# A change to a kernel

A Trainium2 kernel in raw Bass. Each change is traced through the code before it is run; then its result is given, and at the end why.

## The inputs

The reference program's inputs, by name, type and shape:

~~~text
x: float32 [6250, 256]
src: int32 [200000]
dst: int32 [200000]
edge_weight: float32 [200000]
L0_gnn_weight: float32 [256, 256]
L0_gnn_bias: float32 [256]
L0_mix_Wq: float32 [256, 256]
L0_mix_bq: float32 [256]
L0_mix_Wk: float32 [256, 256]
L0_mix_bk: float32 [256]
L0_mix_Wv: float32 [256, 256]
L0_mix_bv: float32 [256]
L0_mix_Wo: float32 [256, 256]
L0_mix_bo: float32 [256]
L0_mix_W1: float32 [256, 1024]
L0_mix_b1: float32 [1024]
L0_mix_W2: float32 [1024, 256]
L0_mix_b2: float32 [256]
L0_mix_ln1_g: float32 [256]
L0_mix_ln1_b: float32 [256]
L0_mix_ln2_g: float32 [256]
L0_mix_ln2_b: float32 [256]
L0_ffn_gamma: float32 [256]
L0_ffn_beta: float32 [256]
L0_ffn_Wr: float32 [256, 8]
L0_ffn_br: float32 [8]
L0_ffn_W1: float32 [8, 256, 512]
L0_ffn_b1: float32 [8, 512]
L0_ffn_W2: float32 [8, 512, 256]
L0_ffn_b2: float32 [8, 256]
~~~

## The kernel

This version passes the check below. Parts that the changes do not touch are left out, as marked.

~~~python
import concourse.bass as bass
from concourse import mybir
from contextlib import ExitStack
F32 = mybir.dt.float32
BF16 = mybir.dt.bfloat16
F16 = mybir.dt.float16
F32R = mybir.dt.float32r
I32 = mybir.dt.int32
I16 = mybir.dt.int16
U32 = mybir.dt.uint32
ALU = mybir.AluOpType
ACT = mybir.ActivationFunctionType
AX = mybir.AxisListType.X
ds = bass.ds
P = 128
N = 6250
NE = 200000
# ... lines 18 to 36 left out
STREAMS = 2
# ... lines 38 to 46 left out
NF = 4
RECW = NF
# ... lines 49 to 57 left out
ROOM = STREAMS * (RUN - 1)
HALF = 8
UNITS = HALF // 2
NG = (NE + NB * (ROOM + P - 1)) // P
STEPS_G = -(-NG // HALF)
NG = STEPS_G * HALF
ROWS = 4
HOTS = 3
AHEAD_HOT = HOTS - 1
AHEAD_LOW = AHEAD_HOT + 1
WIN = 8
NWIN = -(-STEPS_G // WIN)
NPART = 4
WT = WIN * HALF
FIRST = 2 * HALF
NSLOT = NG * P
assert NG % NPART == 0 and NG // NPART <= 512
ZERO_DMAS = 14
assert NSLOT * RECW % (P * ZERO_DMAS) == 0
ZW0 = NSLOT * RECW // (P * ZERO_DMAS)
DUMP = 2048
# ... lines 79 to 115 left out
def wait(eng, sem, value, passed=None):
# ... lines 117 to 121 left out
    def __init__(self, eng, sem, passed=None):
        self.eng, self.sem, self.base, self.off, self.k, self.passed = eng, sem, 0, 0, 0, passed
# ... lines 124 to 159 left out
def program(nc, x, src, dst, edge_weight, gnn_w, gnn_b, Wq, bq, Wk, bk, Wv, bv, Wo, bo,
            W1, b1, W2, b2, ln1_g, ln1_b, ln2_g, ln2_b, gamma, beta, Wr, br, eW1, eb1, eW2, eb2, out):
    support = nc.dram_tensor("support", (NB * P, D), F32).ap()
    slots = nc.dram_tensor("slots", (NSLOT + STREAMS * DUMP, RECW), BF16).ap()
# ... lines 164 to 167 left out
    with ctx:
        def sem(name):
            return ctx.enter_context(nc.semaphore(name))
        def alloc(stack, name, shape, dt=F32):
            return stack.enter_context(nc.sbuf_tensor(name, shape, dt))
        ident = alloc(ctx, "ident", [P, P])
# ... lines 174 to 177 left out
        ps = [ctx.enter_context(nc.psum_tensor(f"ps{i}", [P, 512], F32)) for i in range(8)]
        early = ExitStack()
# ... lines 180 to 210 left out
        before = alloc(sorting, "before", [P, DUP, DUP, CH], BF16)
        fresh = alloc(sorting, "fresh", [P, CH, NB + 1])
        k16 = alloc(sorting, "k16", [P, 2])
        zeros = alloc(sorting, "zeros", [P, ZEROS], BF16)
# ... lines 215 to 217 left out
        ea = alloc(raw, "ea", [P, ECP])
        eb = alloc(raw, "eb", [P, ECP])
        ec = alloc(raw, "ec", [P, ECP])
        ed = alloc(raw, "ed", [P, ECP])
        ee = alloc(raw, "ee", [P, ECP])
        raw.close()
        marks = alloc(sorting, "marks", [P, JT, MROWS, CH], F16)
        piece = alloc(sorting, "piece", [P, JT, P, CH], BF16)
        spread = alloc(sorting, "spread", [P, JT, RUN, NF, CH], BF16)
        place = alloc(sorting, "place", [P, JT, RUN, CH], BF16)
        same = alloc(sorting, "same", [P, DUP, DUP, CH], BF16)
        rec = [alloc(sorting, f"rec{k}", [P, CH, RUN, RECW], BF16) for k in range(2)]
        onehot = [alloc(sorting, f"onehot{k}", [P, JT, NB, CH], BF16) for k in range(2)]
        st_pos = [alloc(sorting, f"st_pos{k}", [P, CH], I32) for k in range(2)]
        tot = alloc(sorting, "tot", [P, STREAMS, NB])
        gcount = alloc(sorting, "gcount", [P, NB])
        gint = alloc(sorting, "gint", [P, NB], I32)
        runs = alloc(sorting, "runs", [P, STREAMS, NB + 1])
        runs_i = alloc(sorting, "runs_i", [P, 3, STREAMS, NB + 1], I32)
        runs_h = alloc(sorting, "runs_h", [P, 2, STREAMS, NB + 1], F16)
        nrun = alloc(sorting, "nrun", [P, CH, NB + 1], F32)
        first = alloc(sorting, "first", [P, CH, NB + 1])
        shift = alloc(sorting, "shift", [P, CH, NB + 1])
        reach = alloc(sorting, "reach", [P, CH, NB + 1])
        top_shift = [alloc(sorting, f"top_shift{k}", [P, CH]) for k in range(2)]
        rank = alloc(sorting, "rank", [P, NB, CH], F16)
        pos = alloc(sorting, "pos", [P, BATCH])
        low_b = alloc(sorting, "low_b", [P, BATCH], BF16)
        high_b = alloc(sorting, "high_b", [P, BATCH], BF16)
        xin = alloc(sorting, "xin", [P, GB, D])
        xn1 = alloc(sorting, "xn1", [P, GB, D])
        xnT1 = alloc(sorting, "xnT1", [P, KC, GB * P])
        shift1 = alloc(sorting, "shift1", [P, GB])
        total = alloc(sorting, "total", [P, 2, GB])
        less_mean = alloc(sorting, "less_mean", [P, GB])
        sup_sb = alloc(sorting, "sup_sb", [P, GB, D])
        tally = alloc(sorting, "tally", [P, NQ * CH, NB], F16)
        flags = alloc(sorting, "flags", [P, KEPT, JT * NB * CH], BF16)
# ... lines 256 to 262 stand in the diff
        t_w = [alloc(early, f"t_w{a}", [P, WT]) for a in range(2)]
        rows = [alloc(early, f"rows{h}", [P, HALF, D]) for h in range(ROWS)]
        hot = [alloc(early, f"hot{h}", [P, HALF, P]) for h in range(HOTS)]
        is_low = [alloc(early, f"is_low{h}", [P, P, HALF], BF16) for h in range(2)]
        iota_x = alloc(early, "iota_x", [P, P, HALF], BF16)
        nought = alloc(early, "nought", [P, 2 * (P + 4)])
        apart = alloc(early, "apart", [P, 432 - E * HC])
        xa = alloc(early, "xa", [P, GB, D])
        xf = alloc(early, "xf", [P, GB, D])
        xn = alloc(early, "xn", [P, GB, D])
        xb2 = alloc(early, "xb2", [P, GB, D])
        xnT = alloc(early, "xnT", [P, KC, GB * P])
        qneg = alloc(early, "qneg", [P, KC, GB * P])
        qphi = alloc(early, "qphi", [P, KC, GB * P])
        attnT = xnT
        tmp = qneg[:, :, :].rearrange("p c n -> p (c n)").rearrange("p (t d) -> p t d", d=D)
        fin = alloc(early, "fin", [P, GB, D])
        h1 = alloc(early, "h1", [P, GB, D])
        hT = xnT
        uT = alloc(early, "uT", [P, FC, GB * P])
        iota_g = uT[:, 0:4, :].rearrange("p a n -> p (a n)")[:, 0:NG]
        gflags = uT[:, 4:8, :].rearrange("p a n -> p (a n)")[:, 0:NG]
        kraw, kneg, krelu, kphi = tmp[:, 0:2, :], tmp[:, 2:4, :], fin[:, 0:2, :], fin[:, 2:4, :]
        vaug = h1[:, :, :].rearrange("p t d -> p (t d)")[:, 0:2 * KC * (P + 4)].rearrange("p (a c e) -> p a c e", a=2, c=KC)
        R = alloc(early, "R", [P, NB + 1, D])
        early.close()
        late = ExitStack()
        work = alloc(late, "work", [P, 5, GB * D])
        lrow_b = alloc(late, "lrow_b", [P, 2, D])
        router_f = alloc(late, "router_f", [P, KC, E])
        br_b = alloc(late, "br_b", [P, E])
        tri_l = alloc(late, "tri_l", [P, P])
        tok_all = alloc(late, "tok_all", [P, NB], I32)
        part_col = alloc(late, "part_col", [P, 1])
        first_row = alloc(late, "first_row", [P, E])
        empty = alloc(late, "empty", [P, 2, ZW])
        zx = [alloc(late, f"zx{r}", [P, GB, ZW]) for r in range(ZB)]
        zT = alloc(late, "zT", [P, KC, GB * P])
        lstats = alloc(late, "lstats", [P, GB, 6])
# ... lines 302 to 311 left out
        run = alloc(late, "run", [P, GB + 1, E])
# ... lines 313 to 315 left out
        pos_r = [alloc(late, f"pos_r{r}", [P, TOPK, GB], I32) for r in range(ZB)]
        tail_f = alloc(late, "tail_f", [P, E])
        tail_i = alloc(late, "tail_i", [P, E], I32)
        filled_i = alloc(late, "filled_i", [P, E], I32)
        tiles_i = alloc(late, "tiles_i", [P, E], I32)
# ... lines 321 to 328 left out
        expert_i = alloc(late, "expert_i", [P, TURNS], I32)
        row_i = alloc(late, "row_i", [P, TURNS], I32)
# ... lines 331 to 357 left out
        z_ready = sem("z_ready")
# ... lines 359 to 386 left out
        sup_stored = sem("sup_stored")
# ... lines 388 to 395 left out
        conv_done = sem("conv_done")
# ... lines 397 to 403 left out
        carried = sem("carried")
        r_zero = sem("r_zero")
# ... lines 406 to 420 left out
        trh_done = sem("trh_done")
        trhc_done = sem("trhc_done")
        ff1_done = sem("ff1_done")
        relu_done = sem("relu_done")
        ff2_done = sem("ff2_done")
        fin_read = sem("fin_read")
        var2_done = sem("var2_done")
        std2_done = sem("std2_done")
        mix_done = sem("mix_done")
        resid_stored = sem("resid_stored")
        late_in = sem("late_in")
        v_done = sem("v_done")
        var_t = sem("var_t")
        std_t = sem("std_t")
        z_done = sem("z_done")
        zt_done = sem("zt_done")
        ztc_done = sem("ztc_done")
        logit_done = sem("logit_done")
        gap_done = sem("gap_done")
        exp_done = sem("exp_done")
        mask_done = sem("mask_done")
        rank_done = sem("rank_done")
        place_done = sem("place_done")
        const_l = sem("const_l")
        bias_in = sem("bias_in")
        cols_in = sem("cols_in")
        weights_in = sem("weights_in")
        picked = sem("picked")
        ztt_done = sem("ztt_done")
        w1_done = sem("w1_done")
        empty_in = sem("empty_in")
        tail_done = sem("tail_done")
        tail_sent = sem("tail_sent")
        map_done = sem("map_done")
        tz_done = sem("tz_done")
        up_done = sem("up_done")
        gelu_done = sem("gelu_done")
        down_done = sem("down_done")
# ... lines 459 to 466 stand in the diff
        v_stored = [sem(f"v_stored{k}") for k in range(3)]
        z_sent = [sem(f"z_sent{k}") for k in range(ZB)]
        zt_in = [sem(f"zt_in{k}") for k in range(RING)]
        MIXW_DMAS = 18
        LATE_DMAS = 4
        SCAT_ALL = NQ * CH // STREAMS * 16
        STORES = 16 * (FULL + 1)
        EARLY = (3, 4, 6, 7)
        LATER = (5, 0, 1, 2)
        def flagged(q, k, kept):
            if kept:
                return flags[:, ds(q, 1), :].rearrange("p a (j b c) -> p (a j) b c", b=NB, c=CH)
            return onehot[k][:, :, :, :]
        def converted(s):
            return 1 if s * HALF < FIRST else s // WIN + 2
        def blocks(g):
            return GB if g < FULL else 1
        def stores_before(g, k):
            return 16 * len(range(k, g + 1, 3))
        def sends_before(g, k):
            return sum(16 * TOPK * blocks(n) for n in range(k, g + 1, ZB))
        def needed(k):
            return k + LEAD - 2 if k < STEPS else FULL
        block = ctx.enter_context(nc.Block())
        @block.sync
        def _(sp):
            split = P * EDGE_COLS
            sp.wait_ge(e_ready, 1)
            for buf, a, done in ((eb[:, :].bitcast(I32), src, src_in), (ea[:, :].bitcast(I32), dst, edges_in),
                                 (ec[:, :], edge_weight, edges_in)):
                sp.dma_start(buf[:, 0:EDGE_COLS], a[0:split].rearrange("(p j) -> p j", p=P)).then_inc(done, 16)
                with nc.allow_non_contiguous_dma(reason="the edges left over, one a partition"):
                    sp.dma_start(buf[0:TAILE, EDGE_COLS:EDGE_COLS + 1], a[split:NE].rearrange("(p j) -> p j", j=1)).then_inc(done, 16)
            def load_x(to, g, nb, done):
                if nb == GB:
                    sp.dma_start(to[:, :, :], x[ds(g * (GB * P), GB * P), :].rearrange("(t p) d -> p t d", p=P)).then_inc(done, 16)
                else:
                    sp.dma_start(to[0:LASTN, 0, :], x[FULL * GB * P:N, :]).then_inc(done, 16)
            load_x(xin, 0, GB, x_in)
            for w, a in ((wg_sb[:, :, :], gnn_w), (wkv_sb[:, :, 0:D], Wk), (wkv_sb[:, :, D:2 * D], Wv),
                         (wq_sb[:, :, :], Wq), (wo_sb[:, :, :], Wo), (w1_sb[:, :, :], W1), (w2_sb[:, :, :], W2)):
                sp.dma_start(w, a.rearrange("(c p) n -> p c n", p=P)).then_inc(mixw_in, 16)
            for n, a in enumerate((bo, b2, ln1_g, ln1_b, ln2_g, ln2_b, gnn_b)):
                sp.dma_start(row_b[:, n, :], a.partition_broadcast(P)).then_inc(mixw_in, 16)
            sp.dma_start(bkv_b[:, 0:D], bk.partition_broadcast(P)).then_inc(mixw_in, 16)
            sp.dma_start(bkv_b[:, D:2 * D], bv.partition_broadcast(P)).then_inc(mixw_in, 16)
            with nc.allow_non_contiguous_dma(reason="bias columns, a few kilobytes"):
                sp.dma_start(bq_col[:, :], bq.rearrange("(c p) -> p c", p=P)).then_inc(mixw_in, 16)
                sp.dma_start(b1_col[:, :], b1.rearrange("(c p) -> p c", p=P)).then_inc(mixw_in, 16)
            with sp.Fori(1, FULL) as g:
                sp.wait_ge(xn_done, g)
                load_x(xin, g, GB, x_in)
            sp.wait_ge(xn_done, FULL)
            load_x(xin, FULL, 1, x_in)
            sp.wait_ge(op_done, KEPT)
            sp.wait_ge(oh_read, NQ + KEPT)
            sp.wait_ge(z_ready, 1)
            sp.dma_start(R[:, :, :].rearrange("p a d -> p (a d)").bitcast(BF16).rearrange("p (a w) -> p a w", w=ZEROS),
                         zeros[:, None, :].to_broadcast([P, (NB + 1) * D * 2 // ZEROS, ZEROS])).then_inc(r_zero, 16)
# ... lines 526 to 539 stand in the diff
            load_x(xf, 0, GB, xf_in)
            with nc.allow_non_contiguous_dma(reason="bias columns, a few kilobytes"):
                for e in range(E):
                    sp.dma_start(b1_cols[:, e, :], eb1[e, :].rearrange("(f p) -> p f", p=P)).then_inc(cols_in, 16)
            def load_rows(to, a, g, done):
                row = g * (GB * P)
                sp.dma_start(to[:, 0:blocks(g), :], a[row:row + blocks(g) * P, :].rearrange("(t p) d -> p t d", p=P)).then_inc(done, 16)
            def load_expert(e):
                for n, (w, chunks) in enumerate(((eW1, KC), (eW2, HC))):
                    sp.dma_start(w_all[:, e, n, :].rearrange("p (c n) -> p c n", c=chunks),
                                 w[e, :, :].rearrange("(c p) n -> p c n", p=P)).then_inc(weights_in, 16)
            def first_tail_loads():
                sp.wait_ge(ff2_done, FULL + 1)
                sp.wait_ge(xnb_stored, STORES)
                sp.wait_ge(resid_stored, 16 * FULL)
                for g in range(3):
                    if g < 2:
                        load_rows(xb[g], xnb, g, xb_in[g])
                    load_rows(y[g], resid, g, y_in[g])
                for k, a in enumerate((gamma, beta)):
                    sp.dma_start(lrow_b[:, k, :], a.partition_broadcast(P)).then_inc(late_in, 16)
                sp.dma_start(br_b[:, :], br.partition_broadcast(P)).then_inc(late_in, 16)
                sp.dma_start(router_f[:, :, :], Wr.rearrange("(c p) n -> p c n", p=P)).then_inc(late_in, 16)
                for e in EARLY:
                    load_expert(e)
            def store_resid(g):
                row = g * (GB * P)
                sp.wait_ge(mix_done, g + 1)
                sp.dma_start(resid[row:row + blocks(g) * P, :].rearrange("(t p) d -> p t d", p=P),
                             fin[:, 0:blocks(g), :]).then_inc(resid_stored, 16)
            for s in range(STEPS_G + 2):
                for b in kv_at(s):
                    g = b // GB + 1
                    if b % GB == 0 and g <= FULL:
                        sp.wait_ge(kxn_done, g)
                        load_x(xa, g, blocks(g), xa_in)
                    if b % GB == 0 and g == FULL + 1:
                        sp.wait_ge(kxn_done, g)
                        load_x(xa, 0, GB, xa_in)
                if s % WIN == 2 and s // WIN + 2 < NWIN:
                    load_slots(s // WIN + 2)
# ... lines 581 to 613 left out
            sp.wait_ge(carried, NG)
# ... lines 615 to 650 left out
        def _(pool):
# ... lines 652 to 658 left out
            pool.iota(blank[:, :, :].rearrange("p t c -> p (t c)").bitcast(I16).rearrange("p (t c) -> p t c", c=RECW)[:, :, RECW - 1],
                      [[1, ZW0 // RECW]], base=0, channel_multiplier=0).then_inc(z_ready, 1)
# ... lines 661 to 671 left out
            pool.affine_select(out=ident[:, :], in_=ones[:, :], compare_op=ALU.is_equal, fill=0.0, base=0,
# ... lines 673 to 681 left out
            for s in range(STREAMS):
                pool.memset(runs[:, s, NB:NB + 1], float(NSLOT + s * DUMP))
# ... lines 684 to 689 left out
            def scatter(q, k):
                wait_apart(pool, idx_done, q + 1, pool_passed)
                for c in range(CH):
# ... lines 693 to 697 left out
                    pool.indirect_dma_start(
                        out=slots, out_offset=bass.IndirectOffsetOnAxis(ap=st_pos[k][0:KP, c:c + 1], axis=0),
# ... lines 700 to 708 left out
            pool.iota(iota_x[:, :, :], [[1, P], [0, HALF]], base=0, channel_multiplier=0, allow_small_or_imprecise_dtypes=True)
            pool.iota(iota_g, [[1, NG]], base=0, channel_multiplier=0, allow_small_or_imprecise_dtypes=True).then_inc(iota_done, 1)
            for s in range(STEPS_G):
                a, h = s // WIN % 2, s % ROWS
                if s % WIN == 0 or s * HALF == FIRST:
                    pool.wait_ge(dst_done, converted(s))
                for j in range(HALF):
                    if j % 2 == 0 and s >= ROWS:
                        pool.wait_ge(summed, (s - ROWS) * UNITS + j // 2 + 1)
                    col = s % WIN * HALF + j
# ... lines 719 to 725 left out
            for t in range(2):
                pool.iota(empty[:, t, TOK:TOK + 1].bitcast(I32), [[0, 1]], base=NB * P + t, channel_multiplier=2)
# ... lines 728 to 745 left out
            def add_pair(i):
# ... lines 747 to 754 left out
                for t in range(width(i)):
                    pool.indirect_dma_start(
                        out=out, out_offset=bass.IndirectOffsetOnAxis(ap=zt[i % RING][:, t, TOK:TOK + 1].bitcast(I32), axis=0),
# ... lines 758 to 777 left out
        def _(pe):
# ... lines 779 to 804 left out
            pe.matmul(ps[6][0:NB, 0:1], lhsT=gspan[:, 0, :], rhs=ident[:, 0:1], start=True, stop=True).then_inc(gcol_done, 1)
            def transposes(nb, source, banks, done):
                for c in range(KC):
                    for j in range(nb):
                        last = pe.transpose(ps[banks[c]][:, j * P:(j + 1) * P], source[:, j, c * P:(c + 1) * P], ident[:, :])
# ... lines 810 to 843 left out
                    half, o = c // (CH // 2), c % (CH // 2) * (RUN * NF)
                    if o == 0 and not (isinstance(q, int) and q == 0):
                        pe.wait_ge(rec_done, q * 2 + (half - 1))
                    for j in range(JT):
                        last = pe.matmul(ps[2 + half][:, o:o + RUN * NF], lhsT=piece[:, j, :, c], rhs=spread[:, j, :, :, c],
                                         start=(j == 0), stop=(j == JT - 1))
                    if c % (CH // 2) == CH // 2 - 1:
                        last.then_inc(sorted_, 1)
            def products(i, j):
                if j == 0:
                    pe.wait_ge(trc_done, i + 1)
                if j >= 2 or not (isinstance(i, int) and i == 0):
                    pe.wait_ge(sup_read, i * GB + (j - 1))
                for c in range(KC):
                    last = pe.matmul(ps[5 + j % 2][:, 0:D], lhsT=xnT1[:, c, j * P:(j + 1) * P], rhs=wg_sb[:, c, :],
                                     start=(c == 0), stop=(c == KC - 1))
                last.then_inc(sup_done, 1)
            def turn(i, nb):
                pe.wait_ge(xn_done, i + 1)
                if not (isinstance(i, int) and i == 0):
                    pe.wait_ge(trc_done, i)
                transposes(nb, xn1, (4, 7), tr_done)
            def pair(i, nb, nxt, kept):
                ranks(i * 2 + 1, 1, kept >= 1)
                if nb > 1:
                    products(i, 1)
                    products(i, 2)
                    products(i, 3)
                sort(i * 2, 0)
                if nb or nxt:
                    ranks(i * 2 + 2, 0, kept == 2)
                if nxt:
                    turn(i + 1, nxt)
                sort(i * 2 + 1, 1, (0,))
                if nxt:
                    products(i + 1, 0)
                sort(i * 2 + 1, 1, (1,))
            pe.wait_ge(mixw_in, 16 * MIXW_DMAS)
            ranks(0, 0, True)
# ... lines 883 to 888 stand in the diff
                last = pe.matmul(ps[k][:, 0:w], lhsT=ones[0:NB, :], rhs=gflags[0:NB, k * w:(k + 1) * w], start=True, stop=True)
# ... lines 890 to 899 stand in the diff
                        last = pe.matmul(ps[q][:, t * D:(t + 1) * D], lhsT=hot[o][:, q * 2 + t, :], rhs=rows[h][:, q * 2 + t, :],
                                         start=True, stop=True)
                    last.then_inc(summed, 1)
            def turn_keys(g):
                pe.wait_ge(kxn_done, g + 1)
                if g:
                    pe.wait_ge(ktrc_done, g)
                transposes(blocks(g), xn, (4, 5), ktr_done)
            def key_value(b):
                g, j = b // GB, b % GB
                pe.wait_ge(ktrc_done, g + 1)
                if b:
                    pe.wait_ge(kraw_done, b)
                    pe.wait_ge(v_read, b)
                for c in range(KC):
                    last = pe.matmul(ps[6][:, :], lhsT=xnT[:, c, j * P:(j + 1) * P], rhs=wkv_sb[:, c, :],
                                     start=(c == 0), stop=(c == KC - 1))
                last.then_inc(kv_done, 1)
            def accumulate(b):
                n = P if b < NB - 1 else LASTN
                pe.wait_ge(kphi_done, b + 1)
                for c in range(KC):
                    last = pe.matmul(ps[7][:, c * (P + 4):c * (P + 4) + P + 1], lhsT=kphi[0:n, b % 2, c * P:(c + 1) * P],
                                     rhs=vaug[0:n, b % 2, c, 0:P + 1], start=False, stop=False, skip_group_check=True)
                last.then_inc(acc_done, 1)
            def query(n, nb):
                T = nb * P
                pe.wait_ge(trc2_done, n + 1)
                for hh in range(KC):
                    for c in range(KC):
                        last = pe.matmul(ps[4 + hh][:, 0:T], lhsT=wq_sb[:, c, hh * P:(hh + 1) * P], rhs=xnT[:, c, 0:T],
                                         start=(c == 0), stop=(c == KC - 1))
                last.then_inc(q_done, 1)
            def attention(n, nb, prev):
                T = nb * P
                pe.wait_ge(qphi_done, n + 1)
                if n == 0:
                    pe.wait_ge(kvbd_done, 1)
                if prev:
                    pe.wait_ge(fin_read, n)
                for hh in range(KC):
                    pe.matmul(ps[6 + hh][:, 0:T], lhsT=kvbd[:, hh, :], rhs=qphi[:, hh, 0:T], start=True, stop=True)
                    last = pe.matmul(ps[4 + hh][:, 0:T], lhsT=ksel[:, hh, :], rhs=qphi[:, hh, 0:T], start=True, stop=True)
                last.then_inc(att_done, 1)
            def projected(n, nb):
                pe.wait_ge(attn_done, n + 1)
                for j in range(nb):
                    for c in range(KC):
                        last = pe.matmul(ps[4 + j // 2][:, (j % 2) * D:(j % 2 + 1) * D], lhsT=attnT[:, c, j * P:(j + 1) * P],
                                         rhs=wo_sb[:, c, :], start=(c == 0), stop=(c == KC - 1))
                last.then_inc(wo_done, 1)
            def hidden(n, nb, chunks):
                T = nb * P
                if 0 in chunks:
                    pe.wait_ge(trhc_done, n + 1)
                for f in chunks:
                    if f >= 2:
                        pe.wait_ge(relu_done, n * FC + (f - 1))
                    for c in range(KC):
                        last = pe.matmul(ps[4 + f % 2][:, 0:T], lhsT=w1_sb[:, c, f * P:(f + 1) * P], rhs=hT[:, c, 0:T],
                                         start=(c == 0), stop=(c == KC - 1))
                    last.then_inc(ff1_done, 1)
            def contracted(n, j, nb):
                if j == 0:
                    pe.wait_ge(relu_done, n * FC + FC)
                for f in range(FC):
                    last = pe.matmul(ps[6 + j // 2][:, (j % 2) * D:(j % 2 + 1) * D], lhsT=uT[:, f, j * P:(j + 1) * P],
                                     rhs=w2_sb[:, f, :], start=(f == 0), stop=(f == FC - 1))
                if j == nb - 1:
# ... lines 969 to 974 stand in the diff
                    key_value(b)
                    if b % GB == GB - 1:
                        turn_keys(b // GB + 1)
                    if b:
                        accumulate(b - 1)
                if s == KV_LAST + 1:
                    accumulate(NB - 1)
                    pe.matmul(ps[7][:, 0:2 * (P + 4)], lhsT=ones[:, :], rhs=nought[:, 0:2 * (P + 4)],
                              start=False, stop=True).then_inc(kvacc_done, 1)
                for g in range(FULL + 1):
                    l, nb = local(g, s), blocks(g)
                    if l == 9 or l == 10:
                        hidden(g, nb, range((l - 9) * 4, (l - 8) * 4))
                    if l == 11:
                        for j in range(min(2, nb)):
                            contracted(g, j, nb)
                    if l == 12:
                        for j in range(2, nb):
                            contracted(g, j, nb)
                    if l == -1:
                        pe.wait_ge(xn2_done, g + 1)
                        if g:
                            pe.wait_ge(relu_done, g * FC)
                        else:
                            pe.wait_ge(ktrc_done, FULL + 1)
                        transposes(nb, xn, (4, 5), tr2_done)
                    if l == 0:
                        query(g, nb)
                    if l == 2:
                        attention(g, nb, g)
                    if l == 5:
                        projected(g, nb)
                    if l == 8:
                        pe.wait_ge(h1_done, g + 1)
                        transposes(nb, h1, (6, 7), trh_done)
            def turned(g, nb):
                pe.wait_ge(z_done, g + 1)
                for c in range(KC):
                    for j in range(nb):
                        last = pe.transpose(ps[4 + c][:, j * P:(j + 1) * P], zx[g % ZB][:, j, c * P:(c + 1) * P], ident[:, :])
# ... lines 1015 to 1041 left out
            def tz(i):
                pe.wait_ge(zt_in[i % RING], 16 * (i // RING + 1))
                pe.wait_ge(ztt_done, i)
                for c in range(KC):
                    for t in range(width(i)):
                        last = pe.transpose(ps[0][:, c * PT + t * P:c * PT + (t + 1) * P], zt[i % RING][:, t, c * P:(c + 1) * P], ident[:, :])
# ... lines 1048 to 1093 left out
        def _(act):
            act.wait_ge(z_ready, 2)
            for k in range(ZERO_DMAS):
                act.dma_start(slots[0:NSLOT, :].rearrange("(p a t) c -> a p (t c)", p=P, a=ZERO_DMAS)[k, :, :],
                              blank[:, :, :].rearrange("p t c -> p (t c)")).then_inc(slots_zero, 16)
            def split_fields(f):
# ... lines 1100 to 1102 left out
                else:
                    number = (eb, ea)[f - 2][:, :].bitcast(I32).rearrange("p (n c) -> p n c", c=CH)
# ... lines 1105 to 1203 left out
            def weigh_edges(s):
                a, h, o = s // WIN % 2, s % 2, s % HOTS
                act.wait_ge(is_low_done, s + 1)
                act.wait_ge(conv_done, converted(s))
                if s >= HOTS:
                    act.wait_ge(summed, (s - HOTS + 1) * UNITS)
                for k in range(HALF):
                    col = s % WIN * HALF + k
# ... lines 1212 to 1322 left out
        def _(dve):
            seq = Chain(dve, dve_seq, dve_passed)
            srci, dsti, shifted = [e[:, :].bitcast(I32) for e in (eb, ea, ed)]
# ... lines 1326 to 1341 left out
            weight, bits = ec[:, :].bitcast(I32), ee[:, :].bitcast(I32)
# ... lines 1343 to 1432 left out
                    last = dve.bn_stats(out=stats[:, j, :], in_=source[:, j, :])
                seq(last, apart=True)
                for j in range(nb):
                    last = dve.bn_aggr(out=m[:, j, :], in_=stats[:, j, :])
                last.then_inc(done, 1)
            def normalise(i, nb):
                dve.wait_ge(std_done, i + 1)
                seq(dve.reciprocal(out=frs[:, 0:nb], in_=frs[:, 0:nb]))
                dve.tensor_copy(out=mv[:, ds(i * GB, nb), 0], in_=fmv[:, 0:nb, 0])
                dve.tensor_copy(out=rstd[:, ds(i * GB, nb)], in_=frs[:, 0:nb])
                dve.scalar_tensor_tensor(out=shift1[:, 0:nb], in0=fmv[:, 0:nb, 0], scalar=-1.0, in1=frs[:, 0:nb],
                                         op0=ALU.mult, op1=ALU.mult).then_inc(scale_done, 1)
            def pair(i, nb, nxt, kept):
                if not kept:
                    flag(i * 2 + 1, 1, i * 2 + (NQ + 1))
                locate(i * 2, 0)
                position(i * 2, 0, kept)
                spread_out(i * 2, 0)
                if (nb or nxt) and kept < 2:
                    flag(i * 2 + 2, 0, i * 2 + (NQ + 2))
                locate(i * 2 + 1, 1)
                if nxt:
                    normalise(i + 1, nxt)
                position(i * 2 + 1, 1, kept)
                spread_out(i * 2 + 1, 1)
            dve.wait_ge(mixw_in, 16 * MIXW_DMAS)
            normalise(0, GB)
            dve.wait_ge(tallied, NQ)
            over_sort(dve, seq, SORT_SEQ, pair)
            def close_keys():
                dve.wait_ge(kvacc_done, 1)
                for c in range(KC):
                    o = c * (P + 4)
                    seq(dve.tensor_copy(out=ksum[:, c:c + 1], in_=ps[7][:, o + P:o + P + 1]))
                    seq(dve.scalar_tensor_tensor(out=kvbd[:, c, :], in0=bkv_b[:, D + c * P:D + (c + 1) * P], scalar=ksum[:, c:c + 1],
                                                 in1=ps[7][:, o:o + P], op0=ALU.mult, op1=ALU.add))
                    dve.tensor_tensor(out=kvbd[:, c, :], in0=kvbd[:, c, :], in1=blockones[:, :], op=ALU.mult)
                for c in range(KC):
                    last = dve.tensor_scalar(out=ksel[:, c, :], in0=blockones[:, :], scalar1=ksum[:, c:c + 1], scalar2=None, op0=ALU.mult)
# ... lines 1472 to 1487 stand in the diff
                                  op1=ALU.bitwise_and).then_inc(dst_done, 1)
                dve.tensor_scalar(out=bits[0], in0=word, scalar1=P - 1, scalar2=None, op0=ALU.bitwise_and)
                dve.tensor_scalar(out=bits[1], in0=word, scalar1=6, scalar2=0x6000, op0=ALU.logical_shift_left, op1=ALU.bitwise_and)
                dve.tensor_scalar(out=bits[2], in0=word, scalar1=9, scalar2=29, op0=ALU.logical_shift_right, op1=ALU.logical_shift_left)
                seq(dve.tensor_scalar(out=weight, in0=w_word, scalar1=LOW_BITS, scalar2=None, op0=ALU.bitwise_and))
                dve.tensor_copy(out=t_low[a][:, lo:n], in_=bits[0])
                seq(dve.tensor_tensor(out=weight, in0=weight, in1=bits[1], op=ALU.bitwise_or))
                seq(dve.tensor_tensor(out=weight, in0=weight, in1=bits[2], op=ALU.bitwise_or))
                dve.sem_inc(conv_done, 1)
            def select(s):
                a, h = s // WIN % 2, s % 2
                if s >= 2:
                    dve.wait_ge(hot_done, s - 1)
                col = s % WIN * HALF
                dve.tensor_tensor(out=is_low[h][:, :, :], in0=iota_x[:, :, :],
                                  in1=t_low[a][:, None, col:col + HALF].to_broadcast([P, P, HALF]), op=ALU.is_equal).then_inc(is_low_done, 1)
            def carry_on(s):
                _, where = nc.values_load_multi_w_load_instructions(
                    dest_i[0:1, s * HALF:(s + 1) * HALF], [mybir.EngineType.DVE], min_val=0, max_val=NB,
                    skip_runtime_bounds_check_because="a sum over NB rows of flags that are 0 or 1")
                for q in range(UNITS):
                    for t in range(2):
                        g = s * HALF + q * 2 + t
                        there = R[:, ds(where[q * 2 + t], 1), :].rearrange("p a d -> p (a d)")
                        if g:
                            dve.wait_ge(carried, g)
                        if t == 0:
                            dve.wait_ge(summed, s * UNITS + q + 1)
                        dve.tensor_tensor(out=there, in0=there, in1=ps[q][:, t * D:(t + 1) * D], op=ALU.add).then_inc(carried, 1)
            def widen_keys(g):
                dve.wait_ge(xa_in, g * 16 + 16)
                if g:
                    dve.wait_ge(ktr_done, g)
                for j in range(blocks(g)):
                    b = g * GB + j
                    last = dve.tensor_scalar(out=xn[:, j, :], in0=xa[:, j, :], scalar1=mv[:, b, 0:1], scalar2=rstd[:, b:b + 1],
                                             op0=ALU.subtract, op1=ALU.mult)
                last.then_inc(kxn_done, 1)
# ... lines 1526 to 1555 left out
                seq(last)
                for hh in range(KC):
                    dve.wait_ge(qexp_done, n * KC + (hh + 1))
                    last = dve.tensor_tensor(out=qphi[:, hh, 0:T], in0=qphi[:, hh, 0:T], in1=qneg[:, hh, 0:T], op=ALU.add)
                last.then_inc(qphi_done, 1)
            def weigh_heads(n, nb, step):
                T = nb * P
                if step == 0:
                    dve.wait_ge(att_done, n + 1)
                    for hh in range(KC):
                        last = dve.tensor_scalar(out=attnT[:, hh, 0:T], in0=ps[4 + hh][:, 0:T], scalar1=1e-6, scalar2=None, op0=ALU.add)
                    seq(last)
                    dve.reciprocal(out=attnT[:, 0, 0:T], in_=attnT[:, 0, 0:T])
                else:
                    seq(dve.reciprocal(out=attnT[:, 1, 0:T], in_=attnT[:, 1, 0:T]))
                    for hh in range(KC):
                        last = dve.tensor_tensor(out=attnT[:, hh, 0:T], in0=ps[6 + hh][:, 0:T], in1=attnT[:, hh, 0:T], op=ALU.mult)
                    last.then_inc(attn_done, 1)
            def add_halves(nb, to, base, banks):
                for q in range(-(-nb // 2)):
                    w = min(2, nb - 2 * q)
                    last = dve.tensor_tensor(out=to[:, 2 * q:2 * q + w, :], in0=base[:, 2 * q:2 * q + w, :],
                                             in1=ps[banks + q][:, 0:w * D].rearrange("p (t d) -> p t d", d=D), op=ALU.add)
                return last
            def layer_norm(n, nb, t, m, r, std_ready, rows_gb, to):
                dve.wait_ge(std_ready, n + 1)
                seq(dve.reciprocal(out=r[:, 0:nb], in_=r[:, 0:nb]))
                for j in range(nb):
                    last = dve.scalar_tensor_tensor(out=t[:, j, :], in0=t[:, j, :], scalar=m[:, j, 0:1], in1=row_b[:, rows_gb[0], :],
                                                    op0=ALU.subtract, op1=ALU.mult)
                seq(last)
                for j in range(nb):
                    last = dve.scalar_tensor_tensor(out=to[:, j, :], in0=t[:, j, :], scalar=r[:, j:j + 1], in1=row_b[:, rows_gb[1], :],
                                                    op0=ALU.mult, op1=ALU.add)
                return last
            def finish(g, nb):
                seq(layer_norm(g, nb, fin, fmv, frs, std2_done, (4, 5), fin))
                dve.wait_ge(xf_in, g * 16 + 16)
                dve.tensor_tensor(out=fin[:, 0:nb, :], in0=fin[:, 0:nb, :], in1=xf[:, 0:nb, :], op=ALU.add).then_inc(mix_done, 1)
# ... lines 1595 to 1600 stand in the diff
            select(1)
            convert(0, FIRST)
            dve.tensor_scalar(out=gflags[0:NB, :], in0=iota_g[0:NB, :], scalar1=gcol[0:NB, 0:1],
                              scalar2=None, op0=ALU.is_ge).then_inc(flags_done, 1)
            dve.memset(vaug[:, :, :, P:P + 1], 1.0)
            widen_keys(0)
            dve.wait_ge(flags_summed, 1)
            for k in range(NPART):
                w = NG // NPART
                last = dve.tensor_copy(out=dest_i[:, k * w:(k + 1) * w], in_=ps[k][:, 0:w])
            last.then_inc(dest_done, 1)
            dve.wait_ge(dest_done, 1)
            dve.wait_ge(r_zero, 16)
            select(2)
# ... lines 1615 to 1622 stand in the diff
                    if b % GB == 0 and b // GB < FULL:
                        widen_keys(b // GB + 1)
                    phi(b)
                if s == KV_LAST + 1:
                    close_keys()
                for g in range(FULL + 1):
                    l, nb = local(g, s), blocks(g)
                    if l == 13:
                        dve.wait_ge(ff2_done, g + 1)
                        if g:
                            dve.wait_ge(resid_stored, g * 16)
                        add_halves(nb, fin, h1, 6).then_inc(fin_read, 1)
                    if l == 14:
                        dve.wait_ge(fin_read, g + 1)
                        moments(fin, nb, fmv, var2_done)
                    if l == (17 if g < FULL else 16):
                        finish(g, nb)
                    if l == -2:
                        widen(g, nb)
                    if l == 1:
                        queries(g, nb)
                    if l in (3, 4):
                        weigh_heads(g, nb, l - 3)
                    if l == 5:
                        seq(dve.tensor_tensor(out=xn[:, 0:nb, :], in0=xn[:, 0:nb, :], in1=wide(0, nb), op=ALU.add))
                    if l == 6:
                        dve.wait_ge(wo_done, g + 1)
                        seq(add_halves(nb, tmp, xn, 4))
                        moments(tmp, nb, gmv, var1_done)
                    if l == 7:
                        layer_norm(g, nb, tmp, gmv, grs, std1_done, (2, 3), h1).then_inc(h1_done, 1)
                    if l == 9:
                        dve.wait_ge(trh_done, g + 1)
                        dve.tensor_tensor(out=h1[:, 0:nb, :], in0=h1[:, 0:nb, :], in1=wide(1, nb), op=ALU.add)
            def read(g):
                k, nb = g % 3, blocks(g)
                dve.wait_ge(xb_in[g % 2], 16 * (g // 2 + 1))
                dve.wait_ge(y_in[k], 16 * (g // 3 + 1))
                base = xb[g % 2]
# ... lines 1662 to 1711 left out
            def weigh_shares(n):
# ... lines 1713 to 1722 left out
                dve.tensor_copy(out=z[:, 0:nb, TOK].bitcast(I32), in_=tok_all[:, n * GB:n * GB + nb])
# ... lines 1724 to 1881 left out
~~~

## The check

Each version is built for the chip and then run in the instruction-level simulator with its race detector on. The run must end, and the outputs must be finite and agree with the reference within bounds. A version can fail by a data race, a semaphore race, a deadlock, NaN or inf, wrong values, a read of memory that it has not written, or a refusal by the build. The simulator fills memory that was never written with NaN and refuses most reads of bytes that still belong to an earlier tile.

## Change 1, to the kernel above

~~~diff
--- before.py
+++ after.py
@@ -256,7 +256,9 @@
         blank = alloc(sorting, "blank", [P, ZW0 // RECW, RECW], BF16)
         sorting.close()
         dest_i = alloc(early, "dest_i", [P, NG], I32)
-        raws = [alloc(early, f"raws{a}", [P, WT, RECW], BF16) for a in range(2)]
+        lines = alloc(early, "lines", [P, P, RECW], BF16)
+        raws = alloc(early, "raws", [P, WT, RECW], BF16)
+        ident_b = alloc(early, "ident_b", [P, WT], BF16)
         t_bits = alloc(early, "t_bits", [P, 3, WT], I32)
         t_dst = [alloc(early, f"t_dst{a}", [P, WT], I32) for a in range(2)]
         t_low = [alloc(early, f"t_low{a}", [P, WT], BF16) for a in range(2)]
@@ -459,8 +461,10 @@
         y_done = sem("y_done")
         y_added = sem("y_added")
         scattered = [sem(f"scattered{k}") for k in range(2)]
-        first_in = sem("first_in")
-        raw_in = [sem(f"raw_in{k}") for k in range(2)]
+        lines_in = sem("lines_in")
+        lines_turned = sem("lines_turned")
+        raw_copied = sem("raw_copied")
+        ident_b_done = sem("ident_b_done")
         gathered = [[sem(f"gathered{h}{q}") for q in range(UNITS)] for h in range(ROWS)]
         xb_in = [sem(f"xb_in{k}") for k in range(2)]
         y_in = [sem(f"y_in{k}") for k in range(3)]
@@ -526,14 +530,13 @@
             for s in range(STREAMS):
                 sp.wait_ge(scattered[s], SCAT_ALL)
             sp.wait_ge(sup_stored, STORES)
-            table = slots[0:NSLOT, :].rearrange("(g p) c -> p g c", p=P)
+            table = slots[0:NSLOT, :].rearrange("(g p) c -> g p c", p=P)
             def load_slots(w):
                 n = min(WT, NG - w * WT)
-                if w >= 2:
-                    sp.wait_ge(conv_done, w)
-                lo = FIRST if w == 0 else 0
-                sp.dma_start(raws[w % 2][:, lo:n, :], table[:, w * WT + lo:w * WT + n, :]).then_inc(raw_in[w % 2], 16)
-            sp.dma_start(raws[0][:, 0:FIRST, :], table[:, 0:FIRST, :]).then_inc(first_in, 16)
+                if w:
+                    sp.wait_ge(lines_turned, w)
+                sp.dma_start(lines[0:n, :, :], table[w * WT:w * WT + n, :, :]).then_inc(lines_in, 16)
+            sp.wait_ge(r_zero, 16)
             load_slots(0)
             load_x(xa, 0, GB, xa_in)
             load_slots(1)
@@ -883,6 +886,14 @@
             turn(0, GB)
             products(0, 0)
             over_sort(pe, None, 0, pair)
+            def turn_lines(w, bank):
+                n = min(WT, NG - w * WT)
+                pe.wait_ge(lines_in, w * 16 + 16)
+                for f in range(RECW):
+                    last = pe.matmul(bank[:, f * WT:f * WT + n], lhsT=lines[0:n, :, f], rhs=ident_b[0:n, 0:n], start=True, stop=True)
+                last.then_inc(lines_turned, 1)
+            pe.wait_ge(ident_b_done, 1)
+            turn_lines(0, ps[6])
             pe.wait_ge(flags_done, 1)
             for k in range(NPART):
                 w = NG // NPART
@@ -890,10 +901,16 @@
             last.then_inc(flags_summed, 1)
             pe.wait_ge(dest_done, 1)
             def sum_half(s):
-                h, o = s % ROWS, s % HOTS
+                h, o, w = s % ROWS, s % HOTS, s // WIN + 1
+                turning = s % WIN == 1 and w < NWIN
+                if turning:
+                    pe.wait_ge(carried, s * HALF)
+                    turn_lines(w, ps[UNITS - 1])
                 pe.wait_ge(hot_done, s + 1)
                 for q in range(UNITS):
                     pe.wait_ge(gathered[h][q], (s // ROWS + 1) * 32)
+                    if turning and q == UNITS - 1:
+                        pe.wait_ge(raw_copied, w + 1)
                     if s:
                         pe.wait_ge(carried, (s - 1) * HALF + (q + 1) * 2)
                     for t in range(2):
@@ -969,6 +986,7 @@
                     last.then_inc(ff2_done, 1)
             pe.matmul(ps[7][:, 0:2 * (P + 4)], lhsT=ones[:, :], rhs=nought[:, 0:2 * (P + 4)], start=True, stop=False)
             turn_keys(0)
+            pe.wait_ge(raw_copied, 1)
             for s in range(STEPS_G):
                 sum_half(s)
                 for b in kv_at(s):
@@ -1472,16 +1490,19 @@
                 last.then_inc(kvbd_done, 1)
             def wide(row, nb):
                 return row_b[:, row:row + 1, :].to_broadcast([P, nb, D])
+            def take_lines(w, bank):
+                n = min(WT, NG - w * WT)
+                dve.wait_ge(lines_turned, w + 1)
+                if w:
+                    dve.wait_ge(conv_done, w + 1)
+                dve.tensor_copy(out=raws[:, 0:n, :], in_=bank[:, 0:RECW * WT].rearrange("p (c t) -> p t c", c=RECW)[:, 0:n, :]).then_inc(raw_copied, 1)
             def convert(w, lo=0, hi=WT):
                 a, n = w % 2, min(hi, NG - w * WT)
-                words = raws[a][:, :, :].rearrange("p t c -> p (t c)").bitcast(I32).rearrange("p (t c) -> p t c", c=2)
+                words = raws[:, :, :].rearrange("p t c -> p (t c)").bitcast(I32).rearrange("p (t c) -> p t c", c=2)
                 w_word, word = words[:, lo:n, 0], words[:, lo:n, 1]
                 bits = [t_bits[:, k, lo:n] for k in range(3)]
                 weight = t_w[a][:, lo:n].bitcast(I32)
-                if w == 0 and lo == 0:
-                    dve.wait_ge(first_in, 16)
-                else:
-                    dve.wait_ge(raw_in[a], w // 2 * 16 + 16)
+                dve.wait_ge(raw_copied, w + 1)
                 if w >= 2:
                     dve.wait_ge(hot_done, (w - 1) * WIN)
                 dve.tensor_scalar(out=t_dst[a][:, lo:n], in0=word, scalar1=16, scalar2=0x1FFF, op0=ALU.logical_shift_right,
@@ -1595,6 +1616,8 @@
             for s in range(STREAMS):
                 dve.wait_ge(scattered[s], SCAT_ALL)
             dve.wait_ge(sup_stored, STORES)
+            dve.tensor_copy(out=ident_b[:, :], in_=ident[:, 0:WT]).then_inc(ident_b_done, 1)
+            take_lines(0, ps[6])
             convert(0, 0, FIRST)
             dve.wait_ge(iota_done, 1)
             select(0)
@@ -1615,8 +1638,11 @@
             for s in range(STEPS_G):
                 if s + AHEAD_LOW < STEPS_G:
                     select(s + AHEAD_LOW)
+                turning = s % WIN == 1 and s // WIN + 1 < NWIN
+                if turning:
+                    take_lines(s // WIN + 1, ps[UNITS - 1])
                 carry_on(s)
-                if s % WIN == 1 and s // WIN + 1 < NWIN:
+                if turning:
                     convert(s // WIN + 1)
                 for b in kv_at(s):
                     keys(b)
~~~

### Trace

**Step 1. Inventory.**
- Allocation: `raws` goes from two [P, WT, RECW] buffers to one. `lines` [P, P, RECW] BF16 and `ident_b` [P, WT] BF16 are new, and later `early` buffers move.
- Semaphores: `first_in` and `raw_in[2]` go; `lines_in`, `lines_turned`, `raw_copied` and `ident_b_done` come.
- SP: the slot table is viewed "g p c". Loads go to `lines[0:n]`, gated by `lines_turned`, with a new wait on `r_zero`.
- PE: `turn_lines` is added, window 0 into `ps[6]` and later windows into `ps[3]`. New waits use `carried`, `raw_copied` and `ident_b_done`.
- DVE: the `ident_b` copy and `take_lines` are added. `convert` reads the single `raws` after `raw_copied`.

**Step 2. Sizes.** NB is 49. `ZERO_DMAS = 14` needs NG*4 divisible by 14, and NG is a multiple of 8. NG = 1624 fits an estimate from NE and small ROOM, giving STEPS_G 203, NWIN 26 and a last window of 1624 - 1600 = 24. WT = 64.

**Step 3. Is the turn the same mapping?** `lines[t, p, f]` holds slot (w*64+t)*128+p. The matmul with `lhsT=lines[0:n, :, f]` (K=n, M=128) and `rhs=ident_b[0:n, 0:n]` gives bank[p, f*64+t] = lines[t, p, f]. `rearrange("p (c t) -> p t c")[:, 0:n, :]` writes raws[p, t, f], the old layout. For w=25, columns f*64..f*64+23 are written and only those are read. Partitions n and above of `lines` are not read. Both operands are BF16 in SBUF, the output is fp32, and 4*64 = 256 columns fit one bank. Each matmul has start=True and disjoint columns; clearing written-bits leaves the earlier field's data in place, as the Trainium skill's PSUM page states.

**Step 4. Do raw bits survive a float matmul?** A record carries bits, and an exponent of all ones times 0 would give NaN. The decoder restores weight bits 13, 14 and 29 to 31 from `word` (`scalar2=0x6000`, then the shift left by 29), so the packing moves them out of fields 0 and 1. Field 3 is a 13-bit row number and field 2 has 12 decoded bits. This fits exponents far from all ones. The same fields already pass as `spread` through PE against `piece` before being scattered, so every real record already came out of an fp32 PSUM sum; a -0 would already be +0, and a second exact pass changes nothing. The packing lines are left out.

Empty slots that no scatter writes come straight from `blank`: the iota is 0..115 (ZW0//RECW = 116), subnormal in bf16. Even flushed to 0, this only changes which row is gathered, and the weight fields are zero. The fp32 to bf16 copy is exact on these values.

**Step 5. First window order.** DVE waits for `scattered` and `sup_stored`, then writes `ident_b` and increments `ident_b_done`. PE waits for it, then for `lines_in` 16. SP issues load 0 after `r_zero`, whose DMA was issued earlier on SP, so there is no cycle. PE sets `lines_turned` to 1, DVE copies and sets `raw_copied` to 1, and convert(0, 0, FIRST) proceeds. `ps[6]` last held `products` output; `sup_stored` at STORES means those were read and stored. PE then fills ps[0..3] with flags, and `pe.wait_ge(raw_copied, 1)` stands before the first `key_value` writes `ps[6]`. `turn_keys(0)` uses banks 4 and 5 only.

**Step 6. Window 1, s=1.** SP load 1 waits for `lines_turned` 1, so PE has finished reading `lines`. PE waits for `carried` 8, set when DVE finishes step 0, whose ps[3] reads are then over. It turns into ps[3], `lines_turned` = 2. DVE in step 1 first does select(4), which needs `hot_done` 3. ACT's step 2 needs `summed` only from s>=HOTS, so it does not need PE's step 1. take_lines(1) then waits for `conv_done` 2: convert(0,0,FIRST) and convert(0,FIRST) give exactly 2, both after their `seq` operations. `raw_copied` = 2 releases PE's q=3 unit. PE units 0 to 2 do not touch ps[3]. DVE does not enter carry_on(1) before the copy, but PE's units 0 to 2 need only `carried` 2, 4, 6, already at 8.

**Step 7. Middle and last trips.** s=97, w=13: `carried` 776 = 97*8, and `conv_done` 14 after window 12 (v+2). select(100) needs `hot_done` 99; ACT step 98 needs `summed` 96*4, done by PE step 95. SP load 13 is issued at SP step 90 after `lines_turned` 13, set at PE step 89. Last: s=193, w=25, load issued at SP step 186. s=201 gives w=26, refused on both engines by `w < NWIN` and its DVE twin. No count is left over.

**Step 8. Reuse of the single `raws`.** take_lines(w) overwrites window w-1. All its readers are DVE instructions in convert(w-1), before `dve.sem_inc(conv_done, 1)`, and the waits of its `seq` operations supply order. The copy's own completion reaches its reader through `dve.wait_ge(raw_copied, w + 1)`. The old `hot_done` guard on t_low and t_w remains and convert keeps its place.

**Step 9. Does `ident_b` overwrite bytes that something still reads?** Relative to `early`, `dest_i` ends at 6496, `lines` at 7520, `raws` at 8032, `ident_b` at 8160. The only sorting-time reader left is the R clear reading `zeros`. Bytes 8032..8160 were in the old `t_bits` (7520..8288), written by both window-0 converts before DVE's `r_zero` wait, but only after `first_in` or `raw_in`, so this is a weak sign for `ident_b`. `lines` sits on the old raws and now waits for `r_zero` anyway.

**Step 10. Moved buffers.** Growth is 1664 - 1024 = 640 bytes. The total cannot be formed. `R` is cleared while sorting runs, so a move matters: its lower edge moves up, away from buffers below; its upper edge could reach `blank`, the last sorting buffer. Whether ACT's zeroing DMAs are ordered before the clear depends on unseen lines. At the tail, `EARLY` weights land while the last group's `fin`, `h1` and `xf` (one block, 1024 bytes each) live. The `fin`+`h1` pair is 8192 bytes, which with upward movement of 640 leaves the first blocks inside their own 4096-byte buffers' old span. The addresses of `w_all` are left out, so this stays a modest risk.

**Step 11. DMA and engine rules.** Each `lines` partition receives 1024 contiguous bytes and partitions come from dim 0. DVE has one PSUM input and writes SBUF. The window loads share `lines_in`, but load w+1 is issued only after `lines_turned`, which needs load w's full 16, so two are never in flight together.

**Step 12. Weighing.** No fault follows from the printed lines. The riskiest new access is the turn into ps[3] amid `sum_half`, closed by `pe.wait_ge(carried, s * HALF)` before it and `pe.wait_ge(raw_copied, w + 1)` after it. The remaining doubt is the 640-byte shift of the `early` layout. The forecast is a pass.

Verdict before the run: it passes the check (chance of passing: 77 in 100).

### Result

The version passed the check. It also gave the right result on a Trainium2 chip.

## Why change 1 passed

A near version failed with a data race:

~~~text
RaceCondition: Single-core race (core 0)
WRITE(lines) without proper synchronization with prior op READ(zeros) that updates r_zero to 16, but this WRITE only waited on r_zero >= 0. Both are SDMA packets (numbered per (queue, engine) ring, over the whole run, in the order their producers registered them): prior is packets on HWDGE queue of SP (qSPDynamicHW) engines 0,1,2,3,4,5,6,7,8,9,10,11,12,13,14,15 (#37 on engine 0); current is packets on HWDGE queue of SP (qSPDynamicHW) engines 0,1,2,3,4,5,6,7,8,9,10,11,12,13,14,15 (#38 on engine 0): the two DMAs spray these bytes over their engines differently (or the simulator does not know whi [cut]
[cut]
~~~

From that version to this one:

~~~diff
--- before.py
+++ after.py
@@ -537,4 +537,5 @@
                     sp.wait_ge(lines_turned, w)
                 sp.dma_start(lines[0:n, :, :], table[w * WT:w * WT + n, :, :]).then_inc(lines_in, 16)
+            sp.wait_ge(r_zero, 16)
             load_slots(0)
             load_x(xa, 0, GB, xa_in)
~~~

The weakest place is the first write of `lines`. It lies on bytes that still hold the sorting buffer `zeros`, which the `R` clear reads by a DMA on SP. That clear increments `r_zero`. In this version `sp.wait_ge(r_zero, 16)` stands before `load_slots(0)`, so all 16 increments have come before `lines[0:n, :, :]` is written; later loads follow it on SP. The near version differs only by that line, and its message names the pair: WRITE(lines) against READ(zeros), having waited only on `r_zero >= 0`.

The deciding rule comes from the message and the DMA page. Queue order protects a read from a later write only where both run on the same SDMA engine; across engines it does not, and here the wait on the clear's completion semaphore orders them. The message says that the two DMAs spray these bytes over their engines differently, or that the simulator does not know something about this; the printed line is cut there. `zeros` is read over 128 partitions, while `lines` is written over 64 in the first window.

The old `raws[0]` began at the same offset, right after `dest_i`, and had no such wait. Its protection was likely its 128-partition shape, which puts each partition on the same engine as the clear.

The turn through `ps[3]` is held by `pe.wait_ge(carried, s * HALF)` before it and `pe.wait_ge(raw_copied, w + 1)` before unit 3.

The trace in hindsight. The forecast was right. Step 9 decided it: it names the `R` clear reading `zeros` as the remaining reader and closes `lines` with the `r_zero` wait. It gives no reason why the old load could do without the wait, and step 12 ranks `ps[3]` above this place. The recount agrees: offsets 6496, 7520, 8032 and 8160, growth of 640 bytes, `carried` 776, `conv_done` 14, loads at steps 90 and 186. NG = 1624 in step 2 is an estimate, since the lines for NB and RUN are left out. Step 4 on the packing, step 9 on there being no other reader, and step 10 on the moved buffers rested on left-out lines. The pass settles these for the simulator, and the chip run gave the right result.

To carry over. When a load's destination overlays a buffer that an earlier DMA on the same queue still reads, and its shape changes from 128 partitions to fewer, check for a wait on the earlier DMA's completion semaphore, because the same bytes may now run on different SDMA engines.
